# A change to a kernel

A Trainium2 kernel in raw Bass. Each change is traced through the code before it is run; then its result is given, and at the end why.

## The inputs

The reference program's inputs, by name, type and shape:

~~~text
x: float32 [625, 512]
src: int32 [20000]
dst: int32 [20000]
edge_type_8: int32 [20000]
L0_gnn_W_self: float32 [512, 512]
L0_gnn_b_self: float32 [512]
L0_gnn_W_rel: float32 [16, 512, 512]
L0_gnn_b_rel: float32 [16, 512]
L0_ffn_router_w: float32 [8, 512]
L0_ffn_router_b: float32 [8]
L0_ffn_fc1_w: float32 [8, 2048, 512]
L0_ffn_fc1_b: float32 [8, 2048]
L0_ffn_fc2_w: float32 [8, 512, 1024]
L0_ffn_fc2_b: float32 [8, 512]
~~~

## The kernel

This version passes the check below. Parts that the changes do not touch are left out, as marked.

~~~python
from contextlib import ExitStack
import concourse.bass as bass
from concourse import mybir
F32 = mybir.dt.float32
F16 = mybir.dt.float16
I32 = mybir.dt.int32
U32 = mybir.dt.uint32
ACT = mybir.ActivationFunctionType
ALU = mybir.AluOpType
AX_X = mybir.AxisListType.X
P = 128
NODES = 625
D = 512
KD = D // P
NT = (NODES + P - 1) // P
PADDED = NT * P
LAST = NODES - (NT - 1) * P
EDGES = 20000
RELS = 8
EXPERTS = 8
HID = 1024
KH = HID // P
EP = 125
EC = EDGES // EP
EDGE_CHUNKS = (EDGES + NT * (P - 1)) // P
COLS_PER_REL = EC // RELS
COLS_PER_TILE = COLS_PER_REL // NT
RING = 20
HALF = RING // 2
SEG = 2 * COLS_PER_REL
TAIL = EDGE_CHUNKS - 4 * SEG
assert TAIL == 1 and SEG == 2 * RING
CH = 1024
REL_CHUNKS = 2
GNN_CHUNKS = REL_CHUNKS * (2 * RELS + 1)
SLOTS = 12
RAW = 4
TOK = 313
SX = 64.0
SW = 64.0
SH = 64.0
SA = 16.0
LN_EPS = 1e-5
def fc1_order(j):
    return 2 * j + 1 if j < 4 else 4 + j
def build(nc, x, src, dst, rel, gnn_w, b_self, b_rel, router_w, router_b, ffn_w, fc1_b, fc2_b, out):
    with ExitStack() as ctx:
        def sb(name, shape, dt):
            return ctx.enter_context(nc.sbuf_tensor(name, shape, dt))
        def sem(name):
            return ctx.enter_context(nc.semaphore(name))
# ... lines 52 to 56 left out
        w_lo = sb("w_lo", [P, SLOTS, CH], F16)
        def self_sb(t):
            return (w_hi[:, KH + t, :] if t < 4 else w_lo[:, KH, :]).bitcast(F32)
        scratch = sb("scratch", [P, 2 * NT * 1024 + (RING + 1) * 1024 + 20 * 456 + (SEG + 1) * P], F16)
        cut = [0]
        def part(cols):
            cut[0] += cols
            return scratch[:, cut[0] - cols:cut[0]]
        rows_out = part(2 * NT * 1024).rearrange("p (q t c) -> p q t c", q=2, t=NT)
        gathered = part((RING + 1) * 1024).rearrange("p (s c) -> p s c", c=1024)
        sort_hot = part(20 * 456).rearrange("p (s c) -> p s c", c=456)
        dest_hot = part((SEG + 1) * P).rearrange("p (s c) -> p s c", c=P)
        cut[0] = 2 * NT * 1024
        def edge_part(rows, dt):
            return part(2 * rows * EC).bitcast(dt).rearrange("p (n c) -> p n c", c=EC)
        edge_in = edge_part(3, I32)
# ... lines 73 to 75 left out
        place = edge_part(2, F32)
        place_i = edge_part(2, I32)
        lo_i = edge_part(2, I32)
        rel_f = edge_part(1, F32)[:, 0, :]
# ... lines 80 to 87 left out
        glu = part(2 * 2 * 320).bitcast(F32).rearrange("p (c n) -> p c n", c=2)
        cwT = part(2 * PADDED).bitcast(F32)[0:EXPERTS, :]
        xn = sb("xn", [P, 2, D], F32)
        bias_row = sb("bias_row", [P, 2, D], F32)
        b_self_row = sb("b_self_row", [P, D], F32)
        ident = sb("ident", [P, P], F32)
        zeros = sb("zeros", [P, D], F16)
        iota_f = sb("iota_f", [P, 176], F32)
        iota_h = sb("iota_h", [P, 176], F16)
        iota_i = sb("iota_i", [P, 176], I32)
        before = sb("before", [P, P], F32)
        ones = sb("ones", [P, EC], F32)
        stats = sb("stats", [P, NT, 6], F32)
        mv = sb("mv", [P, NT, 2], F32)
        rstd = sb("rstd", [P, NT], F32)
        std = sb("std", [P, NT], F32)
        node_f = sb("node_f", [P, 2, EC], F32)
        code_f = sb("code_f", [P, 2, EC], F32)
        part_sum = sb("part_sum", [P, 2, NT], F32)
        pad_i = sb("pad_i", [P, 2, NT], I32)
        pad_f = sb("pad_f", [P, 2, NT], F32)
# ... lines 109 to 112 left out
        pos_hi = sb("pos_hi", [P, 2 * EC], F32)
        bank_f = sb("bank_f", [1, 2, EDGE_CHUNKS], F32)
        bank_i = sb("bank_i", [1, 2, EDGE_CHUNKS], I32)
        code_i = sb("code_i", [P, EDGE_CHUNKS], I32)
        part_i = sb("part_i", [P, 2, EDGE_CHUNKS], I32)
        dest_f = sb("dest_f", [P, 2, EDGE_CHUNKS], F32)
        row_f = sb("row_f", [P, EDGE_CHUNKS], F32)
        row_rel = sb("row_rel", [P, EDGE_CHUNKS], F32)
        row_idx = sb("row_idx", [P, 2, EDGE_CHUNKS], U32)
# ... lines 122 to 138 left out
        ps = ctx.enter_context(nc.psum_tensor("ps", [P, 8, 512], F32))
        ps_flat = ps[:, :, :].rearrange("p b n -> p (b n)")
        rows_dram = nc.dram_tensor("rows_dram", [2 * RELS * PADDED, 2 * D], F16, kind="Internal").ap()
        rows_by_rel = rows_dram.rearrange("(r t p) c -> p r t c", p=P, t=NT)
        s_x = sem("x_loaded")
        s_xpad = sem("x_pad_zeroed")
        s_edges = sem("edges_loaded")
        s_small = sem("small_loaded")
        s_bias = [sem(f"bias_loaded{q}") for q in range(2)]
        s_raw = [sem(f"w_raw_loaded{s}") for s in range(RAW)]
        s_const = sem("consts_ready")
        s_pool = sem("pool_chain")
        s_dve = sem("dve_chain")
# ... lines 152 to 161 left out
        s_bank = sem("bank_table_ready")
        s_hot = sem("sort_hot_ready")
        s_sorted = sem("column_sorted")
        s_dec = sem("list_decoded")
        s_tr = sem("transformed")
        s_row = sem("row_biased")
        s_rhi = sem("row_hi_ready")
        s_rlo = sem("row_lo_ready")
        s_store = [sem(f"rows_stored{q}") for q in range(2)]
# ... lines 171 to 173 left out
        s_seg = sem("chunk_summed")
# ... lines 175 to 197 left out
        def _(sp):
            for n, a in enumerate((src, dst, rel)):
                sp.dma_start(edge_in[0:EP, n, :], a.rearrange("(p c) -> p c", c=EC)).then_inc(s_edges, 16)
            sp.dma_start(x_sb[:, 0:NT - 1, :],
                         x[0:(NT - 1) * P, :].rearrange("(t p) d -> p t d", p=P)).then_inc(s_x, 16)
            sp.wait_ge(s_xpad, 1)
            sp.dma_start(x_sb[0:LAST - 1, NT - 1, :], x[(NT - 1) * P:NODES - 1, :]).then_inc(s_x, 16)
            sp.dma_start(x_sb[LAST - 1:LAST, NT - 1, :], x[NODES - 1:NODES, :]).then_inc(s_x, 16)
            def load_gnn(chunk, slot):
                sp.dma_start(w_raw[:, slot, :], gnn_w[bass.ds(chunk, 1), :, :].rearrange("a p c -> p (a c)"))\
                    .then_inc(s_raw[slot], 16)
            def load_bias(r, q):
                sp.dma_start(bias_row[:, q, :], b_rel[bass.ds(r, 1), :].to_broadcast([P, D]))\
                    .then_inc(s_bias[q], 16)
            load_gnn(0, 0)
            load_gnn(1, 1)
            load_bias(0, 0)
            sp.dma_start(b_self_row[:, :], b_self.to_broadcast([P, D])).then_inc(s_small, 16)
            sp.dma_start(rw_raw[:, :], router_w).then_inc(s_small, 16)
            sp.dma_start(rb_row[:, :], router_b.to_broadcast([P, EXPERTS])).then_inc(s_small, 16)
            sp.dma_start(b1[:, :], fc1_b).then_inc(s_small, 16)
            sp.dma_start(b2[:, :], fc2_b).then_inc(s_small, 16)
            def relation(r, q, first, last):
                sp.wait_ge(s_wlo, 2 * r + 2)
                load_gnn(2 * r + 2, 2 * (1 - q))
                load_gnn(2 * r + 3, 2 * (1 - q) + 1)
                if not last:
                    if not first:
                        sp.wait_ge(s_row, NT * r)
                    load_bias(r + 1, 1 - q)
                sp.wait_ge(s_rlo, NT * (r + 1))
                sp.dma_start(rows_by_rel[:, bass.ds(r, 1), :, :].rearrange("p r t c -> p (r t) c"),
                             rows_out[:, q, :, :]).then_inc(s_store[q], 16)
            relation(0, 0, True, False)
            relation(1, 1, False, False)
            with sp.Fori(1, RELS - 1) as i:
                relation(2 * i, 0, False, False)
                relation(2 * i + 1, 1, False, False)
            relation(2 * RELS - 2, 0, False, False)
            relation(2 * RELS - 1, 1, False, True)
            with sp.Fori(0, EXPERTS * SLOTS // RAW) as i:
                for s in range(RAW):
                    sp.wait_ge(s_wlo, GNN_CHUNKS - RAW + RAW * i + s + 1)
                    sp.dma_start(w_raw[:, s, :],
                                 ffn_w[bass.ds(RAW * i + s, 1), :, :].rearrange("a p c -> p (a c)"))\
                        .then_inc(s_raw[s], 16)
            for t in range(NT):
                sp.wait_ge(s_comb, NT * EXPERTS + t + 1)
                if t < NT - 1:
                    sp.dma_start(out[t * P:(t + 1) * P, :], acc[:, t, :]).then_inc(s_out, 16)
                else:
                    sp.dma_start(out[t * P:NODES - 1, :], acc[0:LAST - 1, t, :]).then_inc(s_out, 16)
                    sp.dma_start(out[NODES - 1:NODES, :], acc[LAST - 1:LAST, t, :]).then_inc(s_out, 16)
            sp.wait_ge(s_store[0], 16 * RELS)
            sp.wait_ge(s_store[1], 16 * RELS)
            sp.wait_ge(s_out, 16 * (NT + 1))
        @block.gpsimd
        def _(pool):
            links = [0]
            def link(ins):
                links[0] += 1
                ins.then_inc(s_pool, 1)
                pool.wait_ge(s_pool, links[0])
# ... lines 261 to 267 left out
            link(pool.tensor_copy(iota_f[:, :], iota_i[:, :]))
            pool.tensor_copy(iota_h[:, :], iota_f[:, :]).then_inc(s_const, 1)
            pool.memset(zeros[:, :], 0.0).then_inc(s_const, 1)
            pool.memset(ones[:, :], 1.0).then_inc(s_const, 1)
            def gather(l, slot):
                pool.indirect_dma_start(gathered[:, slot, :], None, rows_dram[0:(l + 1) * RELS * PADDED, :],
                                        bass.IndirectOffsetOnAxis(ap=ring_idx[:, slot:slot + 1], axis=0))\
                    .then_inc(s_gat[slot], 16)
            def gather_half(l, a, h, batch, summed):
                if summed is not None:
                    pool.wait_ge(s_seg, summed)
                    pool.sem_inc(s_idx, 1)
                at = l * EDGE_CHUNKS + RING * a + HALF * h
                pool.tensor_copy(ring_idx[:, HALF * h:HALF * h + HALF],
                                 row_idx[:, :, :].rearrange("p l c -> p (l c)")[:, bass.ds(at, HALF)])\
                    .then_inc(s_idx, 1)
                pool.wait_ge(s_idx, batch)
                pool.sem_inc(s_pool, 1)
                for s in range(HALF * h, HALF * h + HALF):
                    gather(l, s)
            turns = EDGE_CHUNKS // RING
            for l in range(2):
# ... lines 290 to 301 left out
                if l == 1:
                    pool.wait_ge(s_seg, EDGE_CHUNKS)
                pool.tensor_copy(ring_idx[:, RING:RING + 1],
                                 row_idx[:, l, EDGE_CHUNKS - 1:EDGE_CHUNKS]).then_inc(s_idx, 1)
                pool.wait_ge(s_idx, first + 4 * (turns - 1) + 1)
                gather(l, RING)
        @block.scalar
        def _(act):
            def split_hi(slot, raw, loaded):
                act.wait_ge(s_raw[raw], loaded)
                act.activation(w_hi[:, slot, :], w_raw[:, raw, :], ACT.Copy, scale=SW).then_inc(s_whi, 1)
            def layer_norm_part(n):
                act.wait_ge(s_var, n + 1)
                act.activation(std[:, :], rstd[:, :], ACT.Sqrt).then_inc(s_std, 1)
                for t in range(NT):
                    act.wait_ge(s_xT, NT * n + t + 1)
                    act.activation(xT_hi[:, :, t * P:(t + 1) * P],
                                   ps[:, 5 + t % 2, :].rearrange("p (k m) -> p k m", k=KD),
                                   ACT.Copy, scale=SX).then_inc(s_xhi, 1)
            layer_norm_part(0)
            split_hi(0, 0, 16)
            split_hi(1, 1, 16)
            act.wait_ge(s_small, 16 * 5)
            act.activation(rw_hi[:, :], rw_raw[:, :], ACT.Copy, scale=SW).then_inc(s_rwh, 1)
            def relation(r, q, i):
                for t in range(NT):
                    if t < 2:
                        slot = 2 * (1 - q) + t
                        if t == 0 and not (isinstance(r, int) and r == 0):
                            act.wait_ge(s_tr, NT * r)
                        split_hi(slot, slot, 16 * (i + 1) + 16 * q)
                    act.wait_ge(s_row, NT * r + t + 1)
                    act.activation(rows_out[:, q, t, 0:D], xn[:, t % 2, :], ACT.Copy, scale=SH)\
                        .then_inc(s_rhi, 1)
            relation(0, 0, 0)
            relation(1, 1, 0)
            with act.Fori(1, RELS) as i:
                relation(2 * i, 0, i)
                relation(2 * i + 1, 1, i)
            for t in range(NT):
                act.wait_ge(s_tr, 2 * RELS * NT + t + 1)
                act.activation(self_sb(t), ps[:, 5 + t % 2, :], ACT.Copy, scale=1.0 / (SX * SW))\
                    .then_inc(s_self, 1)
            def split_ffn(slot, n):
                raw = n[1]
                used = GNN_CHUNKS // RAW + (1 if raw < GNN_CHUNKS % RAW else 0)
                split_hi(slot, raw, 16 * (n[0] + used + 1))
            for j in range(KH):
                split_ffn(j, (j // RAW, j % RAW))
            layer_norm_part(1)
            act.wait_ge(s_dif, 1)
            act.activation(soft[:, 1, :], soft[:, 0, :], ACT.Exp).then_inc(s_exp, 1)
            def expert(e, last):
                for j in range(KH):
                    for c in range(2):
                        act.wait_ge(s_fc1, 16 * e + 2 * j + c + 1)
                        act.sem_inc(s_turn, 1)
                        act.activation(silu[:, c, 0:TOK], ps[:, 2 * c, 0:TOK], ACT.Silu,
                                       bias=b1[:, bass.ds(2 * KH * e + j, 1)], scale=1.0 / (SX * SW))\
                            .then_inc(s_silu, 1)
                        act.wait_ge(s_free1, 16 * e + 2 * j + c + 3)
                        act.activation(aT_hi[:, j, c * TOK:(c + 1) * TOK], glu[:, c, 0:TOK], ACT.Copy,
                                       scale=SA / (SX * SW)).then_inc(s_ahi, 1)
                    if j < 4:
                        n = KH + (j if last else 2 * j)
# ... lines 367 to 374 left out
        def _(dve):
            links = [0]
            def link(ins):
                links[0] += 1
                ins.then_inc(s_dve, 1)
                dve.wait_ge(s_dve, links[0])
            def split_lo(slot, raw, hi_count):
                dve.wait_ge(s_whi, hi_count)
                dve.scalar_tensor_tensor(out=w_lo[:, slot, :], in0=w_raw[:, raw, :], scalar=SW,
                                         in1=w_hi[:, slot, :], op0=ALU.mult, op1=ALU.subtract)\
                    .then_inc(s_wlo, 1)
            def layer_norm_part(n):
                for t in range(NT):
                    if n == 0:
                        if t == 0:
                            dve.wait_ge(s_x, 48)
                    ins = dve.bn_stats(stats[:, t, :], x_sb[:, t, :])
                link(ins)
                for t in range(NT):
                    ins = dve.bn_aggr(mv[:, t, :], stats[:, t, :])
                link(ins)
                dve.tensor_scalar(rstd[:, :], mv[:, :, 1], LN_EPS, None, ALU.add).then_inc(s_var, 1)
                dve.wait_ge(s_std, n + 1)
                link(dve.reciprocal(rstd[:, :], std[:, :]))
                def normalise(t):
                    if t >= 2:
                        dve.wait_ge(s_xT, NT * n + t - 1)
                    dve.tensor_scalar(xn[:, t % 2, :], x_sb[:, t, :], mv[:, t, 0:1], rstd[:, t:t + 1],
                                      ALU.subtract, ALU.mult).then_inc(s_xn, 1)
                def low(t):
                    dve.wait_ge(s_xhi, NT * n + t + 1)
                    dve.scalar_tensor_tensor(
                        out=xT_lo[:, :, t * P:(t + 1) * P],
                        in0=ps[:, 5 + t % 2, :].rearrange("p (k m) -> p k m", k=KD), scalar=SX,
                        in1=xT_hi[:, :, t * P:(t + 1) * P], op0=ALU.mult, op1=ALU.subtract)\
                        .then_inc(s_xlo, 1)
                for t in range(NT):
                    normalise(t)
                    if t >= 1:
                        low(t - 1)
                low(NT - 1)
# ... lines 416 to 419 left out
            E = slice(0, EP)
# ... lines 421 to 423 left out
            link(dve.tensor_scalar(edge_l[E, :, :], edge_in[E, 0:2, :], P - 1, None, ALU.bitwise_and))
            dve.tensor_copy(tile_f[E, :, :], edge_t[E, :, :])
            dve.tensor_copy(place[E, :, :], edge_l[E, :, :])
            dve.tensor_copy(node_f[E, 0, :], edge_in[E, 1, :])
            dve.tensor_copy(node_f[E, 1, :], edge_in[E, 0, :])
            link(dve.tensor_copy(rel_f[E, :], edge_in[E, 2, :]))
            link(dve.tensor_scalar(rel_f[E, :], rel_f[E, :], 256.0, 1.0, ALU.mult, ALU.add))
            for l in range(2):
                dve.tensor_tensor(code_f[E, l, :], place[E, l, :], rel_f[E, :], ALU.add)
            for l in range(2):
                for b in range(NT):
                    ins = dve.tensor_scalar(in_bucket[E, l, b, :], tile_f[E, l, :], float(b), None, ALU.is_equal)
# ... lines 436 to 440 left out
            link(ins)
            dve.tensor_copy(part_sum[E, :, :], running[E, :, :, EC - 1]).then_inc(s_sum, 1)
            dve.wait_ge(s_pre, 1)
            early = ps[:, 7, 0:2 * NT].rearrange("p (l b) -> p l b", l=2)
# ... lines 445 to 474 left out
                    link(dve.scalar_tensor_tensor(out=bank_f[:, l, :], in0=iota_f[0:1, 0:EDGE_CHUNKS],
                                                  scalar=pad_f[0:1, l, b:b + 1], in1=bank_f[:, l, :],
                                                  op0=ALU.is_ge, op1=ALU.add))
            dve.tensor_scalar(bank_i[:, :, :], bank_f[:, :, :], 512.0, None, ALU.mult).then_inc(s_bank, 1)
            def sort_hots(r, t, first):
                if not first:
                    dve.wait_ge(s_sorted, COLS_PER_REL * r + COLS_PER_TILE * (t + 1) - COLS_PER_REL)
                for u in range(COLS_PER_TILE):
                    s = COLS_PER_TILE * t + u
                    col = bass.ds(COLS_PER_REL * r + s, 1)
                    dve.tensor_scalar(sort_hot[E, s, 0:P], iota_h[E, 0:P], pos_lo[E, col], None, ALU.is_equal)
                    for v, value in enumerate((node_f, code_f)):
                        at = P + v * EDGE_CHUNKS
                        ins = dve.tensor_scalar(sort_hot[E, s, at:at + EDGE_CHUNKS], iota_h[E, 0:EDGE_CHUNKS],
                                                pos_hi[E, col],
                                                value[E, :, :].rearrange("p l c -> p (l c)")[:, col],
                                                ALU.is_equal, ALU.mult)
                    ins.then_inc(s_hot, 1)
            def dest_hots(l, j, slots):
                for n, s in enumerate(slots):
                    dve.tensor_scalar(dest_hot[:, s, :], iota_h[:, 0:P], dest_f[:, l, bass.ds(j + n, 1)], None,
                                      ALU.is_equal).then_inc(s_dhot, 1)
            def relation(r, q, first, second, i=None):
                for t in range(NT):
                    if t < 2:
                        slot = 2 * (1 - q) + t
                        split_lo(slot, slot, 2 * r + 3 + t)
                    dve.wait_ge(s_tr, NT * r + t + 1)
                    if t == 0:
                        dve.wait_ge(s_bias[q], 16 * (1 if i is None else i + 1))
                    if not (first and t < 2):
                        dve.wait_ge(s_rlo, NT * r + t - 1)
                    dve.scalar_tensor_tensor(out=xn[:, t % 2, :], in0=ps[:, 5 + t % 2, :],
                                             scalar=1.0 / (SX * SW), in1=bias_row[:, q, :],
                                             op0=ALU.mult, op1=ALU.add).then_inc(s_row, 1)
                    sort_hots(r, t, first)
                    if second is not None:
                        s0 = COLS_PER_REL * q + COLS_PER_TILE * t
                        if second > 0:
                            dve.wait_ge(s_seg, COLS_PER_REL * r + (COLS_PER_TILE * (t + 1) - RELS * COLS_PER_REL - SEG))
                        dest_hots(0, COLS_PER_REL * r + (COLS_PER_TILE * t - RELS * COLS_PER_REL),
                                  range(s0, s0 + COLS_PER_TILE))
                    dve.wait_ge(s_rhi, NT * r + t + 1)
                    if t == 0 and i is not None and not (isinstance(i, int) and i == 0):
                        dve.wait_ge(s_store[q], 16 * i)
                    dve.scalar_tensor_tensor(out=rows_out[:, q, t, D:2 * D], in0=xn[:, t % 2, :], scalar=SH,
                                             in1=rows_out[:, q, t, 0:D], op0=ALU.mult, op1=ALU.subtract)\
                        .then_inc(s_rlo, 1)
            def decode(l):
                dve.wait_ge(s_sorted, EC * (l + 1))
                node = ps[:, 7, 0:EDGE_CHUNKS]
                code = ps[:, 7, EDGE_CHUNKS:2 * EDGE_CHUNKS]
                link(dve.tensor_copy(code_i[:, :], code))
                dve.tensor_scalar(part_i[:, 0, :], code_i[:, :], 255, None, ALU.bitwise_and)
                link(dve.tensor_scalar(part_i[:, 1, :], code_i[:, :], 8, None, ALU.logical_shift_right))
                dve.tensor_scalar(dest_f[:, l, :], part_i[:, 0, :], -1.0, None, ALU.add)
                link(dve.tensor_scalar(row_rel[:, :], part_i[:, 1, :], float(PADDED), float(l * RELS * PADDED),
                                       ALU.mult, ALU.add))
                link(dve.tensor_tensor(row_f[:, :], node, row_rel[:, :], ALU.add))
                link(dve.tensor_copy(row_idx[:, l, :], row_f[:, :]))
                dve.sem_inc(s_dec, 1)
            relation(0, 0, True, None, 0)
            relation(1, 1, False, None, 0)
            with dve.Fori(1, RELS // 2) as i:
                relation(2 * i, 0, False, None, i)
                relation(2 * i + 1, 1, False, None, i)
            decode(0)
            half = RELS // 2
            relation(RELS, 0, False, 0, half)
            relation(RELS + 1, 1, False, 0, half)
            with dve.Fori(half + 1, RELS) as i:
                relation(2 * i, 0, False, 1, i)
                relation(2 * i + 1, 1, False, 1, i)
            dest_hots(0, EDGE_CHUNKS - 1, [SEG])
            decode(1)
            dve.wait_ge(s_tr, NT * (2 * RELS + 1))
            for j in range(KH):
                split_lo(j, j % RAW, GNN_CHUNKS + j + 1)
            dve.wait_ge(s_rwh, 1)
            dve.scalar_tensor_tensor(out=rw_lo[:, :], in0=rw_raw[:, :], scalar=SW, in1=rw_hi[:, :],
                                     op0=ALU.mult, op1=ALU.subtract).then_inc(s_rwl, 1)
            dve.tensor_scalar(b1_s[:, :], b1[:, :], SX * SW, None, ALU.mult)
            dve.wait_ge(s_self, NT)
# ... lines 558 to 560 left out
            with dve.Fori(0, 4) as i:
                for g in range(0, SEG, 4):
                    dve.wait_ge(s_seg, SEG * i + (EDGE_CHUNKS - SEG + g + 4))
                    dest_hots(1, SEG * i + g, range(g, g + 4))
            dest_hots(1, EDGE_CHUNKS - 1, [SEG])
            dve.wait_ge(s_seg, 2 * EDGE_CHUNKS)
            for t in range(NT):
                ins = dve.scalar_tensor_tensor(out=self_sb(t), in0=ps[:, t, :], scalar=1.0 / SH,
                                               in1=self_sb(t), op0=ALU.mult, op1=ALU.add)
            link(ins)
# ... lines 571 to 584 left out
            for t in range(NT):
                ins = dve.max_index(top_i[:, t, :], top[:, t, :], logits[:, t, :])
            dve.tensor_tensor(soft[:, 0, :], top[:, :, 1], top[:, :, 0], ALU.subtract).then_inc(s_dif, 1)
            link(ins) if False else None
            dve.wait_ge(s_exp, 1)
# ... lines 590 to 611 left out
            def expert(e, last):
# ... lines 613 to 629 left out
                for t in range(NT):
                    dve.wait_ge(s_fc2, NT * e + t + 1)
                    dve.scalar_tensor_tensor(out=acc[:, t, :], in0=ps[:, 4 + t % 4, :],
                                             scalar=cw_s[:, bass.ds(NT * e + t, 1)], in1=acc[:, t, :],
                                             op0=ALU.mult, op1=ALU.add).then_inc(s_comb, 1)
            with dve.Fori(0, EXPERTS - 1) as e:
                expert(e, False)
            last_expert(expert)
        @block.tensor
        def _(pe):
            def product(to, lhs, rhs, terms, skip=False):
                n = 0
                for k in terms:
                    (lh, ll), (rh, rl) = lhs(k), rhs(k)
                    for a, b in ((lh, rh), (lh, rl), (ll, rh)):
                        ins = pe.matmul(to, a, b, start=(n == 0), stop=(n == 3 * len(terms) - 1))
                        n += 1
                return ins
            def layer_norm_part(n):
                for t in range(NT):
                    pe.wait_ge(s_xn, NT * n + t + 1)
                    if t >= 2:
                        pe.wait_ge(s_xlo, NT * n + t - 1)
                    for k in range(KD):
                        ins = pe.transpose(ps[:, 5 + t % 2, k * P:(k + 1) * P], xn[:, t % 2, k * P:(k + 1) * P],
                                           ident[:, :])
                    ins.then_inc(s_xT, 1)
# ... lines 657 to 661 left out
            pe.matmul(ps[:, 7, 16:16 + 2 * NT], ones[0:EP, 0:P], part_sum[0:EP, :, :].rearrange("p l b -> p (l b)"),
                      start=True, stop=True).then_inc(s_pre, 1)
            pe.wait_ge(s_bank, 1)
            def sum_chunk(slot, hot, bank, n_gathered, n_hot):
                pe.wait_ge(s_gat[slot], n_gathered)
                pe.wait_ge(s_dhot, n_hot)
                for part_at in range(2):
                    ins = pe.matmul(ps_flat[:, bass.ds(bank, D)], dest_hot[:, hot, :],
                                    gathered[:, slot, part_at * D:(part_at + 1) * D], start=False, stop=True,
                                    skip_group_check=True)
                ins.then_inc(s_seg, 1)
            def bank_of(l, j):
                return pe.value_load(bank_i[0:1, l, bass.ds(j, 1)], min_val=0, max_val=(NT - 1) * 512)
            def relation(r, q, first, fresh, second, i=None):
                for t in range(NT):
                    if t == 0:
                        pe.wait_ge(s_wlo, 2 * r + 2)
                    if first and t < 2:
                        pe.wait_ge(s_xlo, NT)
                    else:
                        pe.wait_ge(s_row, NT * r + t - 1)
                    w = lambda k: 2 * q + k // 2
                    product(ps[:, 5 + t % 2, :],
                            lambda k: (xT_hi[:, k, t * P:(t + 1) * P], xT_lo[:, k, t * P:(t + 1) * P]),
                            lambda k: (w_hi[:, w(k), (k % 2) * D:(k % 2 + 1) * D],
                                       w_lo[:, w(k), (k % 2) * D:(k % 2 + 1) * D]),
                            range(KD)).then_inc(s_tr, 1)
                    for u in range(COLS_PER_TILE):
                        s = COLS_PER_TILE * t + u
                        pe.wait_ge(s_hot, COLS_PER_REL * r + s + 1)
                        pe.matmul(ps[:, 7, 0:2 * EDGE_CHUNKS], sort_hot[0:EP, s, 0:P],
                                  sort_hot[0:EP, s, P:P + 2 * EDGE_CHUNKS],
                                  start=(fresh and s == 0), stop=True, skip_group_check=True).then_inc(s_sorted, 1)
                    if second:
                        first_chunk = COLS_PER_REL * r + (COLS_PER_TILE * t - RELS * COLS_PER_REL)
                        s0 = COLS_PER_REL * q + COLS_PER_TILE * t
                        for u in range(COLS_PER_TILE):
                            bank = bank_of(0, first_chunk + u)
                            sum_chunk((s0 + u) % RING, s0 + u, bank,
                                      32 * i + 16 * (q - RELS + 1), first_chunk + u + 1)
            relation(0, 0, True, True, False)
            relation(1, 1, False, False, False)
            with pe.Fori(1, RELS // 2) as i:
                relation(2 * i, 0, False, False, False)
                relation(2 * i + 1, 1, False, False, False)
            pe.wait_ge(s_dec, 1)
            for t in range(NT):
                ins = pe.matmul(ps[:, t, :], zeros[:, 0:P], zeros[:, :], start=True, stop=True)
            half = RELS // 2
            relation(RELS, 0, False, True, True, half)
            relation(RELS + 1, 1, False, False, True, half)
            with pe.Fori(half + 1, RELS) as i:
                relation(2 * i, 0, False, False, True, i)
                relation(2 * i + 1, 1, False, False, True, i)
            sum_chunk(RING, SEG, bank_of(0, EDGE_CHUNKS - 1), 16, EDGE_CHUNKS)
            pe.wait_ge(s_wlo, GNN_CHUNKS)
            for t in range(NT):
                if t < 2:
                    pe.wait_ge(s_row, 2 * RELS * NT)
                else:
                    pe.wait_ge(s_self, t - 1)
                product(ps[:, 5 + t % 2, :],
                        lambda k: (xT_hi[:, k, t * P:(t + 1) * P], xT_lo[:, k, t * P:(t + 1) * P]),
                        lambda k: (w_hi[:, k // 2, (k % 2) * D:(k % 2 + 1) * D],
                                   w_lo[:, k // 2, (k % 2) * D:(k % 2 + 1) * D]),
                        range(KD)).then_inc(s_tr, 1)
            turns = EDGE_CHUNKS // RING
            with pe.Fori(0, 4) as i:
                for s in range(SEG):
                    sum_chunk(s % RING, s, bank_of(1, SEG * i + s), 32 * i + 16 * (turns + s // RING + 1),
                              SEG * i + (EDGE_CHUNKS + s + 1))
            sum_chunk(RING, SEG, bank_of(1, EDGE_CHUNKS - 1), 32, 2 * EDGE_CHUNKS)
            pe.wait_ge(s_self, NT)
            layer_norm_part(1)
            pe.wait_ge(s_xlo, 2 * NT)
            pe.wait_ge(s_rwl, 1)
            pe.wait_ge(s_dec, 2)
            for t in range(NT):
                ins = product(ps[:, 7, t * EXPERTS:(t + 1) * EXPERTS],
# ... lines 741 to 752 left out
            for t in range(NT):
                if t == 4:
                    pe.wait_ge(s_comb, 1)
                pe.matmul(ps[:, 4 + t % 4, :], cwT[:, t * P:(t + 1) * P], b2[:, :], start=True, stop=True)\
                    .then_inc(s_b2, 1)
            pe.wait_ge(s_wlo, GNN_CHUNKS + KH)
            def expert(e, last):
                for j in range(KH):
                    n = fc1_order(j) - (SLOTS - KH)
# ... lines 762 to 789 left out
def last_expert(expert):
    expert(EXPERTS - 1, True)
def kernel(x, src, dst, edge_type_8, L0_gnn_W_self, L0_gnn_b_self, L0_gnn_W_rel, L0_gnn_b_rel,
# ... lines 793 to 821 left out
    for name, a in named.items():
        a = np.ascontiguousarray(a)
        arrays[f"in_{name}"] = a
        args.append(nc.dram_tensor(f"in_{name}", a.shape, mybir.dt.from_np(a.dtype), kind="ExternalInput").ap())
    args.append(nc.dram_tensor("out_x", (NODES, D), F32, kind="ExternalOutput").ap())
# ... lines 827 to 829 left out
~~~

## The check

Each version is built for the chip and then run in the instruction-level simulator with its race detector on. The run must end, and the outputs must be finite and agree with the reference within bounds. A version can fail by a data race, a semaphore race, a deadlock, NaN or inf, wrong values, a read of memory that it has not written, or a refusal by the build. The simulator fills memory that was never written with NaN and refuses most reads of bytes that still belong to an earlier tile.

## Change 1, to the kernel above

~~~diff
--- before.py
+++ after.py
@@ -34,6 +34,7 @@
 REL_CHUNKS = 2
 GNN_CHUNKS = REL_CHUNKS * (2 * RELS + 1)
 SLOTS = 12
+COUNTS = 400
 RAW = 4
 TOK = 313
 SX = 64.0
@@ -65,6 +66,7 @@
         rows_out = part(2 * NT * 1024).rearrange("p (q t c) -> p q t c", q=2, t=NT)
         gathered = part((RING + 1) * 1024).rearrange("p (s c) -> p s c", c=1024)
         sort_hot = part(20 * 456).rearrange("p (s c) -> p s c", c=456)
+        countT = sort_hot[:, 0:3, :].rearrange("p s c -> p (s c)")[0:2 * RELS, 0:2 * PADDED].bitcast(F32)
         dest_hot = part((SEG + 1) * P).rearrange("p (s c) -> p s c", c=P)
         cut[0] = 2 * NT * 1024
         def edge_part(rows, dt):
@@ -88,8 +90,10 @@
         glu = part(2 * 2 * 320).bitcast(F32).rearrange("p (c n) -> p c n", c=2)
         cwT = part(2 * PADDED).bitcast(F32)[0:EXPERTS, :]
         xn = sb("xn", [P, 2, D], F32)
-        bias_row = sb("bias_row", [P, 2, D], F32)
-        b_self_row = sb("b_self_row", [P, D], F32)
+        b_rel_sb = sb("b_rel_sb", [2 * RELS, D], F32)
+        rel_hot = sb("rel_hot", [P, 2, EDGE_CHUNKS, RELS], F16)
+        count = sb("count", [P, NT, 2 * RELS], F32)
+        b_self_row = w_lo[:, KH + 1, :].bitcast(F32)
         ident = sb("ident", [P, P], F32)
         zeros = sb("zeros", [P, D], F16)
         iota_f = sb("iota_f", [P, 176], F32)
@@ -101,8 +105,8 @@
         mv = sb("mv", [P, NT, 2], F32)
         rstd = sb("rstd", [P, NT], F32)
         std = sb("std", [P, NT], F32)
-        node_f = sb("node_f", [P, 2, EC], F32)
-        code_f = sb("code_f", [P, 2, EC], F32)
+        packed = sb("packed", [P, 2, EC, 2], F16)
+        packed_pair = packed[:, :, :, :].rearrange("p l c v -> p (l c v)").bitcast(F32)
         part_sum = sb("part_sum", [P, 2, NT], F32)
         pad_i = sb("pad_i", [P, 2, NT], I32)
         pad_f = sb("pad_f", [P, 2, NT], F32)
@@ -144,7 +148,6 @@
         s_xpad = sem("x_pad_zeroed")
         s_edges = sem("edges_loaded")
         s_small = sem("small_loaded")
-        s_bias = [sem(f"bias_loaded{q}") for q in range(2)]
         s_raw = [sem(f"w_raw_loaded{s}") for s in range(RAW)]
         s_const = sem("consts_ready")
         s_pool = sem("pool_chain")
@@ -164,7 +167,11 @@
         s_sorted = sem("column_sorted")
         s_dec = sem("list_decoded")
         s_tr = sem("transformed")
-        s_row = sem("row_biased")
+        s_brel = sem("b_rel_loaded")
+        s_cnt = sem("counts_ready")
+        s_cntt = sem("counts_transposed")
+        s_cntc = sem("countT_copied")
+        s_bsum = sem("biases_summed")
         s_rhi = sem("row_hi_ready")
         s_rlo = sem("row_lo_ready")
         s_store = [sem(f"rows_stored{q}") for q in range(2)]
@@ -206,35 +213,24 @@
             def load_gnn(chunk, slot):
                 sp.dma_start(w_raw[:, slot, :], gnn_w[bass.ds(chunk, 1), :, :].rearrange("a p c -> p (a c)"))\
                     .then_inc(s_raw[slot], 16)
-            def load_bias(r, q):
-                sp.dma_start(bias_row[:, q, :], b_rel[bass.ds(r, 1), :].to_broadcast([P, D]))\
-                    .then_inc(s_bias[q], 16)
             load_gnn(0, 0)
             load_gnn(1, 1)
-            load_bias(0, 0)
+            sp.dma_start(b_rel_sb[:, :], b_rel).then_inc(s_brel, 16)
             sp.dma_start(b_self_row[:, :], b_self.to_broadcast([P, D])).then_inc(s_small, 16)
             sp.dma_start(rw_raw[:, :], router_w).then_inc(s_small, 16)
             sp.dma_start(rb_row[:, :], router_b.to_broadcast([P, EXPERTS])).then_inc(s_small, 16)
             sp.dma_start(b1[:, :], fc1_b).then_inc(s_small, 16)
             sp.dma_start(b2[:, :], fc2_b).then_inc(s_small, 16)
-            def relation(r, q, first, last):
+            def relation(r, q):
                 sp.wait_ge(s_wlo, 2 * r + 2)
                 load_gnn(2 * r + 2, 2 * (1 - q))
                 load_gnn(2 * r + 3, 2 * (1 - q) + 1)
-                if not last:
-                    if not first:
-                        sp.wait_ge(s_row, NT * r)
-                    load_bias(r + 1, 1 - q)
                 sp.wait_ge(s_rlo, NT * (r + 1))
                 sp.dma_start(rows_by_rel[:, bass.ds(r, 1), :, :].rearrange("p r t c -> p (r t) c"),
                              rows_out[:, q, :, :]).then_inc(s_store[q], 16)
-            relation(0, 0, True, False)
-            relation(1, 1, False, False)
-            with sp.Fori(1, RELS - 1) as i:
-                relation(2 * i, 0, False, False)
-                relation(2 * i + 1, 1, False, False)
-            relation(2 * RELS - 2, 0, False, False)
-            relation(2 * RELS - 1, 1, False, True)
+            with sp.Fori(0, RELS) as i:
+                relation(2 * i, 0)
+                relation(2 * i + 1, 1)
             with sp.Fori(0, EXPERTS * SLOTS // RAW) as i:
                 for s in range(RAW):
                     sp.wait_ge(s_wlo, GNN_CHUNKS - RAW + RAW * i + s + 1)
@@ -330,9 +326,11 @@
                         if t == 0 and not (isinstance(r, int) and r == 0):
                             act.wait_ge(s_tr, NT * r)
                         split_hi(slot, slot, 16 * (i + 1) + 16 * q)
-                    act.wait_ge(s_row, NT * r + t + 1)
-                    act.activation(rows_out[:, q, t, 0:D], xn[:, t % 2, :], ACT.Copy, scale=SH)\
-                        .then_inc(s_rhi, 1)
+                    act.wait_ge(s_tr, NT * r + t + 1)
+                    if t == 0 and not (isinstance(i, int) and i == 0):
+                        act.wait_ge(s_store[q], 16 * i)
+                    act.activation(rows_out[:, q, t, 0:D], ps[:, 5 + (q + t) % 2, :], ACT.Copy,
+                                   scale=SH / (SX * SW)).then_inc(s_rhi, 1)
             relation(0, 0, 0)
             relation(1, 1, 0)
             with act.Fori(1, RELS) as i:
@@ -424,12 +422,12 @@
             link(dve.tensor_scalar(edge_l[E, :, :], edge_in[E, 0:2, :], P - 1, None, ALU.bitwise_and))
             dve.tensor_copy(tile_f[E, :, :], edge_t[E, :, :])
             dve.tensor_copy(place[E, :, :], edge_l[E, :, :])
-            dve.tensor_copy(node_f[E, 0, :], edge_in[E, 1, :])
-            dve.tensor_copy(node_f[E, 1, :], edge_in[E, 0, :])
+            dve.tensor_copy(packed[E, 0, :, 0], edge_in[E, 1, :])
+            dve.tensor_copy(packed[E, 1, :, 0], edge_in[E, 0, :])
             link(dve.tensor_copy(rel_f[E, :], edge_in[E, 2, :]))
             link(dve.tensor_scalar(rel_f[E, :], rel_f[E, :], 256.0, 1.0, ALU.mult, ALU.add))
             for l in range(2):
-                dve.tensor_tensor(code_f[E, l, :], place[E, l, :], rel_f[E, :], ALU.add)
+                dve.tensor_tensor(packed[E, l, :, 1], place[E, l, :], rel_f[E, :], ALU.add)
             for l in range(2):
                 for b in range(NT):
                     ins = dve.tensor_scalar(in_bucket[E, l, b, :], tile_f[E, l, :], float(b), None, ALU.is_equal)
@@ -475,7 +473,7 @@
                     link(dve.scalar_tensor_tensor(out=bank_f[:, l, :], in0=iota_f[0:1, 0:EDGE_CHUNKS],
                                                   scalar=pad_f[0:1, l, b:b + 1], in1=bank_f[:, l, :],
                                                   op0=ALU.is_ge, op1=ALU.add))
-            dve.tensor_scalar(bank_i[:, :, :], bank_f[:, :, :], 512.0, None, ALU.mult).then_inc(s_bank, 1)
+            dve.tensor_copy(bank_i[:, :, :], bank_f[:, :, :]).then_inc(s_bank, 1)
             def sort_hots(r, t, first):
                 if not first:
                     dve.wait_ge(s_sorted, COLS_PER_REL * r + COLS_PER_TILE * (t + 1) - COLS_PER_REL)
@@ -483,30 +481,18 @@
                     s = COLS_PER_TILE * t + u
                     col = bass.ds(COLS_PER_REL * r + s, 1)
                     dve.tensor_scalar(sort_hot[E, s, 0:P], iota_h[E, 0:P], pos_lo[E, col], None, ALU.is_equal)
-                    for v, value in enumerate((node_f, code_f)):
-                        at = P + v * EDGE_CHUNKS
-                        ins = dve.tensor_scalar(sort_hot[E, s, at:at + EDGE_CHUNKS], iota_h[E, 0:EDGE_CHUNKS],
-                                                pos_hi[E, col],
-                                                value[E, :, :].rearrange("p l c -> p (l c)")[:, col],
-                                                ALU.is_equal, ALU.mult)
-                    ins.then_inc(s_hot, 1)
+                    dve.tensor_scalar(sort_hot[E, s, P:P + 2 * EDGE_CHUNKS].bitcast(F32), iota_f[E, 0:EDGE_CHUNKS],
+                                      pos_hi[E, col], packed_pair[E, col], ALU.is_equal, ALU.mult)\
+                        .then_inc(s_hot, 1)
             def dest_hots(l, j, slots):
                 for n, s in enumerate(slots):
                     dve.tensor_scalar(dest_hot[:, s, :], iota_h[:, 0:P], dest_f[:, l, bass.ds(j + n, 1)], None,
                                       ALU.is_equal).then_inc(s_dhot, 1)
-            def relation(r, q, first, second, i=None):
+            def relation(r, q, first, second):
                 for t in range(NT):
                     if t < 2:
                         slot = 2 * (1 - q) + t
                         split_lo(slot, slot, 2 * r + 3 + t)
-                    dve.wait_ge(s_tr, NT * r + t + 1)
-                    if t == 0:
-                        dve.wait_ge(s_bias[q], 16 * (1 if i is None else i + 1))
-                    if not (first and t < 2):
-                        dve.wait_ge(s_rlo, NT * r + t - 1)
-                    dve.scalar_tensor_tensor(out=xn[:, t % 2, :], in0=ps[:, 5 + t % 2, :],
-                                             scalar=1.0 / (SX * SW), in1=bias_row[:, q, :],
-                                             op0=ALU.mult, op1=ALU.add).then_inc(s_row, 1)
                     sort_hots(r, t, first)
                     if second is not None:
                         s0 = COLS_PER_REL * q + COLS_PER_TILE * t
@@ -515,15 +501,13 @@
                         dest_hots(0, COLS_PER_REL * r + (COLS_PER_TILE * t - RELS * COLS_PER_REL),
                                   range(s0, s0 + COLS_PER_TILE))
                     dve.wait_ge(s_rhi, NT * r + t + 1)
-                    if t == 0 and i is not None and not (isinstance(i, int) and i == 0):
-                        dve.wait_ge(s_store[q], 16 * i)
-                    dve.scalar_tensor_tensor(out=rows_out[:, q, t, D:2 * D], in0=xn[:, t % 2, :], scalar=SH,
-                                             in1=rows_out[:, q, t, 0:D], op0=ALU.mult, op1=ALU.subtract)\
-                        .then_inc(s_rlo, 1)
+                    dve.scalar_tensor_tensor(out=rows_out[:, q, t, D:2 * D], in0=ps[:, 5 + (q + t) % 2, :],
+                                             scalar=SH / (SX * SW), in1=rows_out[:, q, t, 0:D],
+                                             op0=ALU.mult, op1=ALU.subtract).then_inc(s_rlo, 1)
             def decode(l):
                 dve.wait_ge(s_sorted, EC * (l + 1))
-                node = ps[:, 7, 0:EDGE_CHUNKS]
-                code = ps[:, 7, EDGE_CHUNKS:2 * EDGE_CHUNKS]
+                node = ps[:, 7, 0:2 * EDGE_CHUNKS:2]
+                code = ps[:, 7, 1:2 * EDGE_CHUNKS:2]
                 link(dve.tensor_copy(code_i[:, :], code))
                 dve.tensor_scalar(part_i[:, 0, :], code_i[:, :], 255, None, ALU.bitwise_and)
                 link(dve.tensor_scalar(part_i[:, 1, :], code_i[:, :], 8, None, ALU.logical_shift_right))
@@ -531,20 +515,21 @@
                 link(dve.tensor_scalar(row_rel[:, :], part_i[:, 1, :], float(PADDED), float(l * RELS * PADDED),
                                        ALU.mult, ALU.add))
                 link(dve.tensor_tensor(row_f[:, :], node, row_rel[:, :], ALU.add))
-                link(dve.tensor_copy(row_idx[:, l, :], row_f[:, :]))
-                dve.sem_inc(s_dec, 1)
-            relation(0, 0, True, None, 0)
-            relation(1, 1, False, None, 0)
+                for v in range(RELS):
+                    dve.tensor_scalar(rel_hot[:, l, :, v], part_i[:, 1, :], float(v), None, ALU.is_equal)
+                dve.tensor_copy(row_idx[:, l, :], row_f[:, :]).then_inc(s_dec, 1)
+            relation(0, 0, True, None)
+            relation(1, 1, False, None)
             with dve.Fori(1, RELS // 2) as i:
-                relation(2 * i, 0, False, None, i)
-                relation(2 * i + 1, 1, False, None, i)
+                relation(2 * i, 0, False, None)
+                relation(2 * i + 1, 1, False, None)
             decode(0)
             half = RELS // 2
-            relation(RELS, 0, False, 0, half)
-            relation(RELS + 1, 1, False, 0, half)
+            relation(RELS, 0, False, 0)
+            relation(RELS + 1, 1, False, 0)
             with dve.Fori(half + 1, RELS) as i:
-                relation(2 * i, 0, False, 1, i)
-                relation(2 * i + 1, 1, False, 1, i)
+                relation(2 * i, 0, False, 1)
+                relation(2 * i + 1, 1, False, 1)
             dest_hots(0, EDGE_CHUNKS - 1, [SEG])
             decode(1)
             dve.wait_ge(s_tr, NT * (2 * RELS + 1))
@@ -564,6 +549,12 @@
                     dest_hots(1, SEG * i + g, range(g, g + 4))
             dest_hots(1, EDGE_CHUNKS - 1, [SEG])
             dve.wait_ge(s_seg, 2 * EDGE_CHUNKS)
+            dve.tensor_scalar(count[:, :, :], ps[:, 7, COUNTS:COUNTS + 2 * RELS * NT].rearrange(
+                "p (t r) -> p t r", t=NT), SH, None, ALU.mult).then_inc(s_cnt, 1)
+            dve.wait_ge(s_cntt, 1)
+            dve.tensor_copy(countT[:, 0:4 * P], ps[0:2 * RELS, 5, :])
+            dve.tensor_copy(countT[:, 4 * P:], ps[0:2 * RELS, 6, 0:P]).then_inc(s_cntc, 1)
+            dve.wait_ge(s_bsum, 1)
             for t in range(NT):
                 ins = dve.scalar_tensor_tensor(out=self_sb(t), in0=ps[:, t, :], scalar=1.0 / SH,
                                                in1=self_sb(t), op0=ALU.mult, op1=ALU.add)
@@ -662,26 +653,29 @@
             pe.matmul(ps[:, 7, 16:16 + 2 * NT], ones[0:EP, 0:P], part_sum[0:EP, :, :].rearrange("p l b -> p (l b)"),
                       start=True, stop=True).then_inc(s_pre, 1)
             pe.wait_ge(s_bank, 1)
-            def sum_chunk(slot, hot, bank, n_gathered, n_hot):
+            def sum_chunk(slot, hot, of, n_gathered, n_hot):
                 pe.wait_ge(s_gat[slot], n_gathered)
                 pe.wait_ge(s_dhot, n_hot)
+                l, j, tile = of
                 for part_at in range(2):
-                    ins = pe.matmul(ps_flat[:, bass.ds(bank, D)], dest_hot[:, hot, :],
-                                    gathered[:, slot, part_at * D:(part_at + 1) * D], start=False, stop=True,
-                                    skip_group_check=True)
-                ins.then_inc(s_seg, 1)
+                    pe.matmul(ps_flat[:, bass.ds(tile * D, D)], dest_hot[:, hot, :],
+                              gathered[:, slot, part_at * D:(part_at + 1) * D], start=False, stop=True,
+                              skip_group_check=True)
+                pe.matmul(ps_flat[:, bass.ds(tile * (2 * RELS) + (7 * 512 + COUNTS + RELS * l), RELS)],
+                          dest_hot[:, hot, :], rel_hot[:, l, bass.ds(j, 1), :].rearrange("p a r -> p (a r)"),
+                          start=False, stop=True, skip_group_check=True).then_inc(s_seg, 1)
             def bank_of(l, j):
-                return pe.value_load(bank_i[0:1, l, bass.ds(j, 1)], min_val=0, max_val=(NT - 1) * 512)
-            def relation(r, q, first, fresh, second, i=None):
+                return l, j, pe.value_load(bank_i[0:1, l, bass.ds(j, 1)], min_val=0, max_val=NT - 1)
+            def relation(r, q, first, second, i=None):
                 for t in range(NT):
                     if t == 0:
                         pe.wait_ge(s_wlo, 2 * r + 2)
                     if first and t < 2:
                         pe.wait_ge(s_xlo, NT)
                     else:
-                        pe.wait_ge(s_row, NT * r + t - 1)
+                        pe.wait_ge(s_rlo, NT * r + t - 1)
                     w = lambda k: 2 * q + k // 2
-                    product(ps[:, 5 + t % 2, :],
+                    product(ps[:, 5 + (q + t) % 2, :],
                             lambda k: (xT_hi[:, k, t * P:(t + 1) * P], xT_lo[:, k, t * P:(t + 1) * P]),
                             lambda k: (w_hi[:, w(k), (k % 2) * D:(k % 2 + 1) * D],
                                        w_lo[:, w(k), (k % 2) * D:(k % 2 + 1) * D]),
@@ -691,7 +685,7 @@
                         pe.wait_ge(s_hot, COLS_PER_REL * r + s + 1)
                         pe.matmul(ps[:, 7, 0:2 * EDGE_CHUNKS], sort_hot[0:EP, s, 0:P],
                                   sort_hot[0:EP, s, P:P + 2 * EDGE_CHUNKS],
-                                  start=(fresh and s == 0), stop=True, skip_group_check=True).then_inc(s_sorted, 1)
+                                  start=False, stop=True, skip_group_check=True).then_inc(s_sorted, 1)
                     if second:
                         first_chunk = COLS_PER_REL * r + (COLS_PER_TILE * t - RELS * COLS_PER_REL)
                         s0 = COLS_PER_REL * q + COLS_PER_TILE * t
@@ -699,25 +693,26 @@
                             bank = bank_of(0, first_chunk + u)
                             sum_chunk((s0 + u) % RING, s0 + u, bank,
                                       32 * i + 16 * (q - RELS + 1), first_chunk + u + 1)
-            relation(0, 0, True, True, False)
-            relation(1, 1, False, False, False)
+            pe.matmul(ps[:, 7, :], zeros[:, 0:P], zeros[:, :], start=True, stop=True)
+            relation(0, 0, True, False)
+            relation(1, 1, False, False)
             with pe.Fori(1, RELS // 2) as i:
-                relation(2 * i, 0, False, False, False)
-                relation(2 * i + 1, 1, False, False, False)
+                relation(2 * i, 0, False, False)
+                relation(2 * i + 1, 1, False, False)
             pe.wait_ge(s_dec, 1)
-            for t in range(NT):
-                ins = pe.matmul(ps[:, t, :], zeros[:, 0:P], zeros[:, :], start=True, stop=True)
+            for t in (*range(NT), 7):
+                pe.matmul(ps[:, t, :], zeros[:, 0:P], zeros[:, :], start=True, stop=True)
             half = RELS // 2
-            relation(RELS, 0, False, True, True, half)
-            relation(RELS + 1, 1, False, False, True, half)
+            relation(RELS, 0, False, True, half)
+            relation(RELS + 1, 1, False, True, half)
             with pe.Fori(half + 1, RELS) as i:
-                relation(2 * i, 0, False, False, True, i)
-                relation(2 * i + 1, 1, False, False, True, i)
+                relation(2 * i, 0, False, True, i)
+                relation(2 * i + 1, 1, False, True, i)
             sum_chunk(RING, SEG, bank_of(0, EDGE_CHUNKS - 1), 16, EDGE_CHUNKS)
             pe.wait_ge(s_wlo, GNN_CHUNKS)
             for t in range(NT):
                 if t < 2:
-                    pe.wait_ge(s_row, 2 * RELS * NT)
+                    pe.wait_ge(s_rlo, 2 * RELS * NT)
                 else:
                     pe.wait_ge(s_self, t - 1)
                 product(ps[:, 5 + t % 2, :],
@@ -732,6 +727,17 @@
                               SEG * i + (EDGE_CHUNKS + s + 1))
             sum_chunk(RING, SEG, bank_of(1, EDGE_CHUNKS - 1), 32, 2 * EDGE_CHUNKS)
             pe.wait_ge(s_self, NT)
+            pe.wait_ge(s_cnt, 1)
+            for t in range(NT):
+                to = ps[0:2 * RELS, 5, t * P:(t + 1) * P] if t < 4 else ps[0:2 * RELS, 6, 0:P]
+                ins = pe.transpose(to, count[:, t, :], ident[:, :])
+            ins.then_inc(s_cntt, 1)
+            pe.wait_ge(s_cntc, 1)
+            pe.wait_ge(s_brel, 16)
+            for t in range(NT):
+                ins = pe.matmul(ps[:, t, :], countT[:, t * P:(t + 1) * P], b_rel_sb[:, :], start=False, stop=True,
+                                skip_group_check=True)
+            ins.then_inc(s_bsum, 1)
             layer_norm_part(1)
             pe.wait_ge(s_xlo, 2 * NT)
             pe.wait_ge(s_rwl, 1)
~~~

### Trace

1. Hunks in order:
 - `COUNTS = 400`, and `countT` as an F32 alias of `sort_hot` slots 0 to 2.
 - `bias_row` goes. `b_rel_sb`, `rel_hot`, `count` arrive, and `b_self_row` becomes `w_lo[:, 9, :]`.
 - `node_f`/`code_f` become `packed` (F16 pairs, with `packed_pair` as their F32 view).
 - `s_bias` and `s_row` go. `s_brel`, `s_cnt`, `s_cntt`, `s_cntc`, `s_bsum` arrive.
 - Sync: bias loads are removed and one loop makes the stores.
 - Scalar: `rows_out` hi is read from PSUM bank `5 + (q + t) % 2`.
 - Vector: packed sort hots, `decode` on interleaved columns, `rel_hot`, lo half from PSUM, then count and transpose copies.
 - Tensor: a third matmul per `sum_chunk` into bank 7, zero matmuls on bank 7, count transposes, and bias matmuls into banks 0 to 4.

2. Sizes. EDGE_CHUNKS = (20000 + 635) // 128 = 161, EC = 160, COLS_PER_REL = 20, COLS_PER_TILE = 4, SEG = 40. A sort row uses 128 + 322 = 450 of 456 halves. Bank 7 has sort columns 0 to 321 and count columns 400 to 479, so the columns are disjoint and end below 512. `countT` needs 1280 halves of 3 × 456 = 1368. These fit.

3. Does packing survive fp32 arithmetic? The low half is node ≤ 624. The high half is code, from 1 to 7·256 + 1 + 127 = 1920, exact in F16. Code ≥ 1 gives a normal fp32 exponent and 1920 is far from inf, so multiplying by 1 keeps the bits and multiplying by 0 gives 0. The slot's F32 start is 912s + 256 bytes, a multiple of 4 within `sort_hot`. Both pointer scalars are F32, which satisfies the shared-dtype condition. `decode` takes columns 0, 2, … and 1, 3, …, 161 each, matching the halves. Empty places decode to dest −1, so their `rel_hot` of relation 0 is multiplied by an all-zero `dest_hot` row. Values hold.

4. Do banks 5 and 6 still alternate? With g = 5r + t, the parity of g is (q + t) % 2. The tensor queue waits `s_rlo` ≥ g − 1, so item g − 2 in that bank has been read by both readers. Scalar reads after `s_tr` ≥ g + 1, and Vector reads after `pe`'s product and after `s_rhi` ≥ g + 1, so the two reads of one bank are ordered. The self products wait `s_rlo` 80. Closed by those waits.

5. `rows_out` reuse: the removed Vector wait on `s_store[q]` moved to Scalar at t = 0 with `16 * i`. Vector follows through `s_rhi`. At i = 0 there is no earlier store. Closed.

6. `b_self_row` in `w_lo` slot 9: relations use slots 0 to 3, `split_lo(j, ...)` before the experts uses 0 to 7, and `self_sb(4)` is slot 8. Printed users leave slot 9 alone until the experts; the read at 558 to 560 is left out.

7. Accumulation bits. `pe.matmul(ps[:, 7, :], zeros..., start=True)` sets the whole bank's bits to a zero sum, and later matmuls add. It is repeated after `s_dec` 1, when `decode(0)` has finished its bank 7 reads: `code_i` and `row_f` are linked, and the increment rides on the later `row_idx` copy. The second zeroing also clears the counts before the first `sum_chunk`. `zeros` is set before `ones` on Pool, and `ones` is already read by the preceding matmul. Sums hold.

8. Does `rel_hot` arrive before its readers? Layer 0: written before the `s_dec` increment that `pe` awaits. Layer 1: `s_dhot` above 161 comes only from Vector instructions after `decode(1)`. Closed.

9. Can the third matmul meet a Vector read in bank 7? Before the change `sum_chunk` wrote banks 0 to 4 only; now it also writes `tile * (2 * RELS) + (7 * 512 + COUNTS + RELS * l)`. The printed Vector readers of bank 7 after that are `decode(1)` and the `count` read.
 The `count` read follows `dve.wait_ge(s_seg, 2 * EDGE_CHUNKS)`, that is 322, after the last chunk. That one is ordered.
 `decode(1)` begins with `dve.wait_ge(s_sorted, EC * (l + 1))`, that is 320.

10. Run the end of relation 15 (r = 15, q = 1, i = 7), t = 4. Tensor: product, then four sort matmuls take `s_sorted` from 316 to 320, then four `sum_chunk` calls for chunks 156 to 159 (first_chunk = 300 + 16 − 160 = 156), each ending in a bank 7 matmul. After the loop, `sum_chunk(RING, SEG, ...)` handles chunk 160, waiting on `s_dhot` 161 and `s_gat[20]` 16.
 Vector: sort hots, `dest_hots` for 156 to 159, wait `s_rhi` 80, the lo half, `dest_hots(0, 160, [SEG])` giving `s_dhot` 161, then `decode(1)`. The next instruction once 320 is met is `link(dve.tensor_copy(code_i[:, :], code))`, reading bank 7; the `node` read comes several links later.

11. Does another wait order them? The last `s_seg` wait in Vector's relation 15 at t = 4 is 300 + (20 − 160 − 40) = 120, so only chunks below 120 are known done. Nothing waits `s_seg` ≥ 161 before `decode(1)`. In the other direction, chunks 156 to 160 wait on gathers and on `s_dhot` ≤ 161, all posted before `decode(1)`; `s_dec` 2 is not awaited by `pe` until much later. So neither order is enforced. Chunk 160 is released by the Vector instruction directly before the read, so the two fall close together.

12. Do disjoint columns rescue it? The Trainium skill on PSUM says that a TensorE write and a VectorE read in the same bank and quadrant collide whichever columns they touch, and that the chip does not arbitrate. Both accesses span all 128 partitions, hence all four quadrants. `decode(0)` escapes because no `sum_chunk` runs before `s_dec` 1. Only `decode(1)` is exposed.

13. Remaining places. Transposes into banks 5 and 6 follow `s_self` 5 and `s_cnt`. `countT` is written after `s_seg` 322, when sort hots are dead, and read after `s_cntc`. Bias matmuls finish before Vector's `s_bsum` wait passes. The scales agree: sums carry SH, counts carry SH, and the later step divides by SH. The semaphore chain `s_cnt`, `s_cntt`, `s_cntc`, `s_bsum` has no cycle.

14. Forecast: arithmetic, accumulation and waiting chains hold, but bank 7 gained a Tensor writer whose last chunks nothing orders against `decode(1)`'s reads. A race detector that counts bank conflicts should stop there, before any output is compared.

Verdict before the run: it fails with a data race (chance of passing: 7 in 100).

### Result

The version failed with a data race.

~~~text
PsumBankConflict: PSUM bank conflict (core 0): DVE READ(ps) and the earlier PE WRITE(ps) both use PSUM bank 7, partitions 0-31, and nothing orders them: the earlier instruction is PE instruction #1783 and engine DVE is only synchronized with PE instructions through #1777.
Prior Instruction I-7489 :  PE Matmult out=[dt.float32@ps_set:R[PE_tmp_7487][[4096, 128], [1, 8]]] in=[dt.float16@rel_hot_set:R[PE_tmp_7479][[2576, 128], [1, 8]], dt.float16@scratch_set+45600:[[46112, 128], [1, 128]]] start_tensor_calc=False stop_tensor_calc=True tile_size=(128, 128) tile_position=(0, 0)  update:S[chunk_summed]++1
Current Instruction I-2915 : DVE TensorCopy wait:S[column_sorted]>=320 out=[dt.int32@code_i_set:[[161, 128], [1, 161]]] in=[dt.float32@ps_set+3585:[[4096, 128], [2, 161]]]  update:S[dve_chain]++1
~~~

## Trying a fix

Steps 9 to 11 found it: the `code_i` copy, I-2915, waits only `column_sorted` 320, while I-7489, PE #1783, writes `rel_hot` counts into bank 7; DVE knows PE through #1777. `decode(1)` must start after `s_seg` 161, counting chunk 160's third matmul.

~~~diff
--- before.py
+++ after.py
@@ -532,4 +532,5 @@
                 relation(2 * i + 1, 1, False, 1)
             dest_hots(0, EDGE_CHUNKS - 1, [SEG])
+            dve.wait_ge(s_seg, EDGE_CHUNKS)
             decode(1)
             dve.wait_ge(s_tr, NT * (2 * RELS + 1))
~~~

The wait counts all 161 layer-0 chunks, so every count matmul ends before the bank 7 reads. Layer-1 chunks need `s_dhot` 162, posted only after `decode(1)`, so the other side is closed. No cycle is visible: `s_dhot` 161 is posted before the wait and layer-0 gathers need only `s_dec` 1. The remaining risk is a later fault in the new count or bias path, or in left-out lines. Chance of passing: 85 in 100.

The patched version passed the check.

The run confirms that the patched version passes the check; it was not run on a chip. The wait cures the fault and gives up the overlap of `decode(1)` with the last layer 0 chunk sums. The forecast's "layer-0 gathers need only `s_dec` 1" is false: `gather_half` also waits on `s_idx` and, where `summed` is given, on `s_seg`. The pool's wait on `s_dec` is a guess at left-out lines.

## Why change 1 failed

The rule is that two engines using one PSUM bank and quadrant need an order, even at disjoint columns. A semaphore count orders a reader only after the writes that the count covers, and 320 sorted columns cover no chunk sum issued behind them. Before the change, chunk sums wrote banks 0 to 4 and `decode(1)` read bank 7, so separate banks protected these lines. A chip would be exposed too: an overlap raises an error and can return wrong data. Whether the two overlap on a given run was not tested.

The trace in hindsight. The verdict was right. Steps 9, 10 and 12 and the conclusion of step 11 decided it: a new PE writer in bank 7, no sufficient wait before `decode(1)`, and no rescue by disjoint columns. One sentence of step 11 is false: "only chunks below 120 are known done" counts the `s_seg` wait alone. The wait for `s_sorted` 320 also covers the matmuls that PE issued before the last sort matmul, so chunks up to 155 are known done, and only chunks 156 to 160 are left without an order. The patched version adds one wait and passes, so the packing, bank alternation, accumulation and count chain of steps 3 to 8 and 13 hold under the check. Step 6 left the read of `b_self_row` open, in left-out lines; the passing run shows no fault there.

To carry over. When a change adds an engine's access to a PSUM bank, list every read and write of that bank by other engines in a shared quadrant, and check that the waits order each against the new access, one way or the other, even if the columns are disjoint.
